# A change to a kernel

A Trainium2 kernel in raw Bass. Each change is traced through the code before it is run; then its result is given, and at the end why.

## The inputs

The reference program's inputs, by name, type and shape:

~~~text
x: float32 [8, 128, 512]
itok_B_1_7: int32 [8]
itok_Bx16_0_63: int32 [8, 16]
itok_B_207_1644: int32 [8]
L0_cond_weight: float32 [512, 512]
L0_cond_bias: float32 [512]
L0_cond_lora_a_weights: float32 [8, 16, 512]
L0_cond_lora_b_weights: float32 [8, 512, 16]
L0_cond_scaling_factors: float32 [8]
L0_attn_w_qkv: float32 [768, 512]
L0_attn_b_qkv: float32 [768]
L0_attn_w_dense: float32 [512, 512]
L0_attn_b_dense: float32 [512]
L0_cond2_Wq: float32 [4096, 512]
L0_cond2_Wk: float32 [1024, 512]
L0_cond2_Wv: float32 [1024, 512]
L0_cond2_Wo: float32 [512, 4096]
L0_cond2_q_norm_w: float32 [128]
L0_cond2_k_norm_w: float32 [128]
L0_cond2_k_cache: float32 [64, 32, 8, 128]
L0_cond2_v_cache: float32 [64, 32, 8, 128]
L0_ffn_W: float32 [512, 512]
L0_ffn_b: float32 [512]
L0_ffn_A: float32 [64, 512]
L0_ffn_B: float32 [512, 64]
L0_ffn_gate_w: float32 [4, 512]
L0_ffn_gate_b: float32 [4]
~~~

## The kernel

This version passes the check below. Parts that the changes do not touch are left out, as marked.

~~~python
from contextlib import ExitStack
import numpy as np
import concourse.bass as bass
from concourse import mybir
ALU = mybir.AluOpType
ACT = mybir.ActivationFunctionType
AX = mybir.AxisListType
F32 = mybir.dt.float32
F32R = mybir.dt.float32r
BF16 = mybir.dt.bfloat16
I32 = mybir.dt.int32
P = 128
B, S, D = 8, 128, 512
KT = D // P
H1, G1, D1 = 32, 8, 16
R1 = 16
C1 = 8
QKV1 = (H1 + 2 * G1) * D1
G, REP, HD = 8, 4, 128
PAGES, PSIZE, NPP = 64, 32, 16
L = PSIZE * NPP
LT = L // P
NT = LT + 1
QKV2 = (REP + 2) * HD
SCALE2 = 1.0 / float(np.sqrt(HD))
EPS = 1e-6
MASKED = -1e30
TWO_PI = (6.28125, 0.0019350051879882812, 3.019916050e-07)
RANKS = (8, 16, 32, 64)
MAXR, NR = 64, 4
W3 = D + NR + MAXR
def wait(eng, sem, value):
    if isinstance(value, int) and value <= 0:
        return
    eng.wait_ge(sem, value)
def hold(eng):
    eng.nop(nofuse=True)
def wide(ap, n):
    return ap.unsqueeze(2).broadcast_to([ap.shape[0], ap.shape[1], n])
def over(ap, n):
    return ap.unsqueeze(1).broadcast_to([ap.shape[0], n, ap.shape[1]])
def phase1(nc, t, x1t_h, x1t_l, ident, consts, raw, raw_in, x1_dram, kv_dram):
    with ExitStack() as ctx:
        sb = lambda n, s, d=F32: ctx.enter_context(nc.sbuf_tensor("a_" + n, s, d))
        sem = lambda n: ctx.enter_context(nc.semaphore("a_" + n))
        ps = ctx.enter_context(nc.psum_tensor("a_ps", [P, 8, 512], F32))
        SC, PT, CTX, M0, M1, M2 = (0, 1), (2, 3), 4, 5, 6, 7
        NQK = H1 + G1
# ... lines 49 to 99 left out
        def slots(eng, slot):
            slot(0)
            with eng.Fori(1, B - 1) as b:
                slot(b)
            slot(B - 1)
        def has_next(b):
            return not (isinstance(b, int) and b == B - 1)
        def has_last(b):
            return not (isinstance(b, int) and b == 0)
        block = ctx.enter_context(nc.Block())
        cond_weights = ((wc, "wc"), (b_cond, "b_cond"))
        qkv_weights = ((wq, "wq"), (b_qkv, "b_qkv"), (cos, "cos"), (sin, "sin"), (ident, "ident"))
        rest = ((blocks, "blocks"), (causal, "causal"), (wd, "wd"), (b_dense, "b_dense"))
        load_tables, table_angles, table_products, table_sines = tables(nc, ctx, t, consts)
        @block.sync
        def _(sp):
            sp.dma_start(adapters[:], t["adapters"]).then_inc(ids_in, 16)
            sp.dma_start(pages[:], t["pages"]).then_inc(ids_in, 16)
            def load(b):
                wait(sp, yt_ps, b)
                wait(sp, low_sb, b)
                sp.dma_start(xt[:], t["xt"][:, :, bass.ds(b, 1), :].rearrange("p k b s -> p k (b s)")).then_inc(xt_in, 16)
                a = sp.value_load(adapters[0:1, bass.ds(b, 1)], min_val=0, max_val=7)
                sp.dma_start(la[:], t["la"][bass.ds(a, 1)].rearrange("a (k p) r -> p (a k) r", p=P)).then_inc(xt_in, 16)
                sp.dma_start(lb[:], t["lb"][bass.ds(a, 1)].rearrange("a r o -> (a r) o")).then_inc(xt_in, 16)
                sp.dma_start(ls[:], t["ls"][bass.ds(a, 1)].rearrange("a r o -> (a r) o")).then_inc(xt_in, 16)
            def load_in(b):
                wait(sp, xb_sb, b)
                sp.dma_start(xin[:], t["x"][bass.ds(b, 1)].rearrange("b s d -> (b s) d")).then_inc(xin_in, 16)
            def store(b):
                sp.wait_ge(x1_sb, b + 1)
                sp.dma_start(x1_dram[bass.ds(b, 1)].rearrange("b s d -> (b s) d"), x1[:]).then_inc(x1_out, 16)
            def gather(b):
                for j in range(NPP):
                    page = sp.value_load(pages[0:1, bass.ds(b * NPP + j, 1)], min_val=0, max_val=PAGES - 1)
                    sp.dma_start(kv_dram[bass.ds(b, 1), :, j * PSIZE:(j + 1) * PSIZE].rearrange("b g s d -> (b g) (s d)"),
                                 t["kv"][bass.ds(page, 1)].rearrange("a g s d -> (a g) (s d)")).then_inc(gathered, 16)
# ... lines 137 to 143 left out
            def slot(b):
                if has_next(b):
                    load(b + 1)
                load_in(b)
                gather(b)
                if has_last(b):
                    store(b - 1)
# ... lines 151 to 155 left out
        def _(pe):
            def low_rank(a):
                pe.wait_ge(xt_in, 64 * (a + 1))
                wait(pe, xl_sb, a - 2)
                for k in range(KT):
                    mm = pe.matmul(ps[0:R1, M0, 0:P], la[:, k], xt[:, k], start=k == 0, stop=k == KT - 1)
                mm.then_inc(low_ps, 1)
# ... lines 163 to 189 left out
            def scores(b, c):
                if c == 0:
                    pe.wait_ge(qt_sb, b + 1)
                if c % 2 == 0:
                    pe.wait_ge(bd_sb, KT * b + c // 2 + 1)
                wait(pe, masked, 8 * b + c - 1)
                pe.matmul(ps[:, SC[c % 2], :], qt[:, c // 2], bd[:, c // 2, 4 * (c % 2):4 * (c % 2) + 4].rearrange("p j s -> p (j s)"),
                          start=True, stop=True).then_inc(sc_ps, 1)
            def turn_probs(b, c):
                pe.wait_ge(exp_done, 8 * b + c + 1)
                n = 4 * b + c // 2
                wait(pe, pt_sb[c % 2], n)
                for j in range(4):
                    mm = pe.transpose(ps[:, PT[c % 2], j * P:(j + 1) * P], pr[:, c % 2, j], ident[:])
                mm.then_inc(pt_ps, 1)
# ... lines 205 to 213 left out
            def turn_context(d):
                pe.wait_ge(cx_sb, d + 1)
                wait(pe, bd_sb, KT * (d + 2 if has_next(d) else d + 1))
                for k in range(KT):
                    mm = pe.transpose(ps[:, M2, k * P:(k + 1) * P], cx[:, k * P:(k + 1) * P], ident[:])
                mm.then_inc(cxt_ps, 1)
            def dense(d):
                pe.wait_ge(cxt_sb, d + 1)
                if has_next(d + 1) and has_next(d):
                    pe.wait_ge(low_sb, d + 3)
                wait(pe, xl_sb, d)
                for k in range(KT):
                    mm = pe.matmul(ps[:, M0, :], cxt[:, k], wd[:, k], start=k == 0, stop=k == KT - 1)
                mm.then_inc(de_ps, 1)
            def turn_x1(d):
                pe.wait_ge(x1_sb, d + 1)
                for k in range(KT):
                    mm = pe.transpose(ps[:, M0, k * P:(k + 1) * P], x1[:, k * P:(k + 1) * P], ident[:])
                mm.then_inc(xt_ps, 1)
            def slot(b):
                nxt, last = has_next(b), has_last(b)
                scores(b, 0)
                if last:
                    context(b - 1, 7)
                if nxt:
                    low_rank(b + 1)
                scores(b, 1)
                if nxt:
                    cond(b + 1)
                if last:
                    turn_context(b - 1)
                turn_probs(b, 0)
                scores(b, 2)
                turn_probs(b, 1)
                scores(b, 3)
                if last:
                    dense(b - 1)
                context(b, 0)
                turn_probs(b, 2)
                context(b, 1)
                scores(b, 4)
                if nxt:
                    project(b + 1)
                turn_probs(b, 3)
                context(b, 2)
                scores(b, 5)
                turn_probs(b, 4)
                context(b, 3)
                if last:
                    turn_x1(b - 1)
                scores(b, 6)
                turn_probs(b, 5)
                context(b, 4)
                scores(b, 7)
                if nxt:
                    turn(b + 1)
                turn_probs(b, 6)
                context(b, 5)
                context(b, 6)
                turn_probs(b, 7)
# ... lines 274 to 286 left out
        def _(act):
            def low_out(a):
                act.wait_ge(low_ps, a + 1)
                wait(act, yt_ps, a)
                act.activation(low[:], ps[0:R1, M0, 0:P], ACT.Copy, scale=ls[:, 0:1]).then_inc(low_sb, 1)
            def y_out(a):
                act.wait_ge(yt_ps, a + 1)
                wait(act, kv_ps, a)
                for o in range(KT):
                    op = act.activation(yt[:, o], ps[:, M1, o * P:(o + 1) * P], ACT.Identity, bias=b_cond[:, o:o + 1])
                op.then_inc(yt_sb, 1)
            def qt_out(a):
                act.wait_ge(qt_ps, a + 1)
                wait(act, sc_ps, 8 * a)
                act.activation(qt[:].rearrange("p k s -> p (k s)"), ps[:, M1, :], ACT.Copy).then_inc(qt_sb, 1)
            def exponent(b, c):
                act.wait_ge(bias_sb, 8 * b + c + 1)
                wait(act, pt_ps, 8 * b + c - 1)
                for j in range(4):
                    h = 4 * c + j
                    op = act.activation(pr[:, c % 2, j], sm[:, c % 2, j], ACT.Exp, bias=nb[:, h:h + 1],
                                        scale=1.0 / D1, accum_out=rs[:, h:h + 1])
                op.then_inc(exp_done, 1)
            def probs_out(b, c):
                act.wait_ge(pt_ps, 8 * b + c + 1)
                wait(act, pv_done, 8 * b + c - 1)
                act.activation(pt[:, c % 2].rearrange("p j s -> p (j s)"), ps[:, PT[c % 2], :], ACT.Copy).then_inc(pt_sb[1], 1)
            def context_out(d):
                act.wait_ge(cxt_ps, d + 1)
                wait(act, de_ps, d)
                act.activation(cxt[:].rearrange("p k s -> p (k s)"), ps[:, M2, :], ACT.Copy).then_inc(cxt_sb, 1)
            def x1_high(d):
                act.wait_ge(xt_ps, d + 1)
                act.activation(x1t_h[:, bass.ds(d, 1)].rearrange("p b k s -> p (b k s)"), ps[:, M0, :], ACT.Copy).then_inc(xh_sb, 1)
            def slot(b):
                nxt, last = has_next(b), has_last(b)
                exponent(b, 0)
                if nxt:
                    low_out(b + 1)
                exponent(b, 1)
                if nxt:
                    y_out(b + 1)
                if last:
                    context_out(b - 1)
                exponent(b, 2)
                probs_out(b, 1)
                exponent(b, 3)
                exponent(b, 4)
                probs_out(b, 3)
                exponent(b, 5)
                if last:
                    x1_high(b - 1)
                exponent(b, 6)
                probs_out(b, 5)
                if nxt:
                    qt_out(b + 1)
                exponent(b, 7)
                probs_out(b, 7)
            load_tables(act)
            low_out(0)
# ... lines 347 to 354 left out
        def _(dve):
            def qkv_out(a):
                dve.wait_ge(q_ps, a + 1)
                wait(dve, rope_ab, a)
                wait(dve, v_sb, a)
                dve.tensor_tensor(qkv[:, 0:D], ps[:, M2, :], b_qkv[:, 0:D], ALU.add)
                dve.wait_ge(kv_ps, a + 1)
                dve.tensor_tensor(qkv[:, D:], ps[:, M1, 0:QKV1 - D], b_qkv[:, D:], ALU.add).then_inc(qkv_sb, 1)
            def rope_sum(a):
                dve.wait_ge(rope_ab, a + 1)
                wait(dve, kt_ps, a)
                dve.tensor_tensor(qr[:], rope_a[:, 0:H1].rearrange("p h d -> p (h d)"),
                                  rope_b[:, 0:H1].rearrange("p h d -> p (h d)"), ALU.add)
                shape = [P, G1, 4, D1]
                dve.tensor_tensor(kr[:], rope_a[:, H1:].unsqueeze(2).broadcast_to(shape),
                                  rope_b[:, H1:].unsqueeze(2).broadcast_to(shape), ALU.add).then_inc(rope_done, 1)
            def keys_out(a, parts):
                dve.wait_ge(kt_ps, a + 1)
                wait(dve, sc_ps, 8 * a)
                for k in parts:
                    dve.tensor_tensor(bd[:, k], over(ps[:, M2, k * P:(k + 1) * P], 8), wide(blocks[:], P), ALU.mult).then_inc(bd_sb, 1)
            def mask(b, c):
                dve.wait_ge(sc_ps, 8 * b + c + 1)
                wait(dve, exp_done, 8 * b + c - 1)
                hold(dve)
                for j in range(4):
                    h = 4 * c + j
                    op = dve.tensor_tensor_reduce(sm[:, c % 2, j], ps[:, SC[c % 2], j * P:(j + 1) * P], causal[:], 1.0, MASKED,
                                                  ALU.add, ALU.max, mx[:, h:h + 1])
                op.then_inc(masked, 1)
                dve.wait_ge(masked, 8 * b + c + 1)
                dve.tensor_scalar(nb[:, 4 * c:4 * c + 4], mx[:, 4 * c:4 * c + 4], -1.0 / D1, None, ALU.mult).then_inc(bias_sb, 1)
            def probs_out(b, c):
                dve.wait_ge(pt_ps, 8 * b + c + 1)
                wait(dve, pv_done, 8 * b + c - 1)
                dve.tensor_copy(pt[:, c % 2].rearrange("p j s -> p (j s)"), ps[:, PT[c % 2], :]).then_inc(pt_sb[0], 1)
            def invert(b):
                dve.wait_ge(exp_done, 8 * (b + 1))
                wait(dve, cx_sb, b)
                dve.reciprocal(ri[:], rs[:]).then_inc(ri_sb, 1)
            def normalize(b):
                dve.wait_ge(ri_sb, b + 1)
                dve.wait_ge(pv_done, 8 * (b + 1))
                wait(dve, cxt_ps, b)
                dve.tensor_tensor(cx[:].rearrange("p (h d) -> p h d", d=D1), ps[:, CTX, :].rearrange("p (h d) -> p h d", d=D1),
                                  wide(ri[:], D1), ALU.mult).then_inc(cx_sb, 1)
            def residual(d):
                dve.wait_ge(de_ps, d + 1)
                dve.wait_ge(xb_sb, d + 1)
                wait(dve, xt_ps, d)
                wait(dve, x1_out, 16 * d)
                dve.tensor_tensor(x1[:], ps[:, M0, :], xb[:], ALU.add).then_inc(x1_sb, 1)
            def x1_rest(d):
                dve.wait_ge(xh_sb, d + 1)
                dve.tensor_tensor(x1t_l[:, bass.ds(d, 1)].rearrange("p b k s -> p (b k s)"), ps[:, M0, :],
                                  x1t_h[:, bass.ds(d, 1)].rearrange("p b k s -> p (b k s)"), ALU.subtract).then_inc(xl_sb, 1)
            def slot(b):
                nxt, last = has_next(b), has_last(b)
                mask(b, 0)
                if last:
                    normalize(b - 1)
                mask(b, 1)
                probs_out(b, 0)
                mask(b, 2)
                mask(b, 3)
                if last:
                    residual(b - 1)
                probs_out(b, 2)
                mask(b, 4)
                if nxt:
                    qkv_out(b + 1)
                mask(b, 5)
                probs_out(b, 4)
                mask(b, 6)
                if nxt:
                    rope_sum(b + 1)
                mask(b, 7)
                if last:
                    x1_rest(b - 1)
                if nxt:
                    keys_out(b + 1, range(1))
                probs_out(b, 6)
                if nxt:
                    keys_out(b + 1, range(1, KT))
                invert(b)
            table_angles(dve)
            dve.wait_ge(qkv_in, 16 * len(qkv_weights))
            qkv_out(0)
            table_products(dve)
            rope_sum(0)
            dve.wait_ge(rest_in, 16 * len(rest))
            keys_out(0, range(KT))
            slots(dve, slot)
            normalize(B - 1)
            residual(B - 1)
            x1_rest(B - 1)
        @block.gpsimd
        def _(pool):
            def rope(a):
                pool.wait_ge(qkv_sb, a + 1)
                wait(pool, rope_done, a)
                qk = qkv[:, 0:NQK * D1].rearrange("p (h d) -> p h d", d=D1)
                half = D1 // 2
                pool.tensor_tensor(rope_a[:], qk, over(cos[:], NQK), ALU.mult)
                pool.tensor_tensor(rope_b[:, :, 0:half], qk[:, :, half:], over(sin[:, 0:half], NQK), ALU.mult)
                pool.tensor_tensor(rope_b[:, :, half:], qk[:, :, 0:half], over(sin[:, half:], NQK), ALU.mult).then_inc(rope_ab, 1)
            def values(a):
                pool.wait_ge(qkv_sb, a + 1)
                wait(pool, pv_done, 8 * a)
                hold(pool)
                pool.tensor_copy(v[:].rearrange("p g d -> p (g d)"), qkv[:, NQK * D1:]).then_inc(v_sb, 1)
            def with_bias(b):
                pool.wait_ge(xin_in, 16 * (b + 1))
                wait(pool, x1_sb, b)
                pool.tensor_tensor(xb[:], xin[:], b_dense[:], ALU.add).then_inc(xb_sb, 1)
            def slot(b):
                with_bias(b)
                if has_next(b):
                    rope(b + 1)
                    values(b + 1)
            pool.wait_ge(qkv_in, 16 * len(qkv_weights))
            rope(0)
            values(0)
            pool.wait_ge(rest_in, 16 * len(rest))
            slots(pool, slot)
def tables(nc, ctx, t, consts):
    mask_row, mask_col, cw, sw = consts
    sb = lambda n, s, d=F32: ctx.enter_context(nc.sbuf_tensor("t_" + n, s, d))
    sem = lambda n: ctx.enter_context(nc.semaphore("t_" + n))
    lens = sb("lens", [P, B], I32)
    lenf = sb("lenf", [P, B])
    key_row = sb("key_row", [P, L])
    key_col = sb("key_col", [P, LT])
    token = sb("token", [P, 1])
    inv = sb("inv", [P, HD // 2])
    norms = sb("norms", [P, 2, HD])
    pos = sb("pos", [P, B])
    angle = sb("angle", [P, B, HD // 2])
    turns = sb("turns", [P, B, HD // 2])
    sine = sb("sine", [P, B, HD // 2])
    half_sine = sb("half_sine", [P, B, HD // 2])
    minus_sine = sb("minus_sine", [P, B, HD // 2])
    cosine = sb("cosine", [P, B, HD // 2])
    loaded, step, sines = sem("loaded"), sem("step"), sem("sines")
    loads = ((lens, "lens"), (token, "token"), (inv, "inv"), (key_col, "key_col"), (norms, "norms"), (key_row, "key_row"))
    def load_tables(act):
        for dst, name in loads:
            act.dma_start(dst[:], t[name]).then_inc(loaded, 16)
    done = [0]
    def then(dve, op):
        done[0] += 1
        op.then_inc(step, 1)
        dve.wait_ge(step, done[0])
    def table_angles(dve):
        dve.wait_ge(loaded, 16 * len(loads))
        then(dve, dve.tensor_copy(lenf[:], lens[:]))
        then(dve, dve.tensor_scalar(pos[:], lenf[:], token[:, 0:1], None, ALU.add))
        then(dve, dve.tensor_tensor(angle[:], wide(pos[:], HD // 2), over(inv[:], B), ALU.mult))
        then(dve, dve.tensor_scalar(turns[:], angle[:], 1.0 / (2 * np.pi), 12582912.0, ALU.mult, ALU.add))
        then(dve, dve.tensor_scalar(turns[:], turns[:], 12582912.0, None, ALU.subtract))
        for part in TWO_PI:
            then(dve, dve.scalar_tensor_tensor(out=angle[:], in0=turns[:], scalar=-part, in1=angle[:], op0=ALU.mult, op1=ALU.add))
        then(dve, dve.tensor_scalar(angle[:], angle[:], 3.1415925, -3.1415925, ALU.min, ALU.max))
        for b in range(B):
            dve.tensor_scalar(mask_row[:, b], key_row[:], lenf[:, b:b + 1], MASKED, ALU.is_ge, ALU.mult)
            dve.tensor_scalar(mask_col[:, b], key_col[:], lenf[:, b:b + 1], MASKED, ALU.is_ge, ALU.mult)
    def table_products(dve):
        dve.wait_ge(sines, 2)
        then(dve, dve.tensor_tensor(cosine[:], half_sine[:], half_sine[:], ALU.mult))
        then(dve, dve.tensor_scalar(cosine[:], cosine[:], -2.0, 1.0, ALU.mult, ALU.add))
        then(dve, dve.tensor_scalar(minus_sine[:], sine[:], -1.0, None, ALU.mult))
        then(dve, dve.tensor_scalar(norms[:, 0], norms[:, 0], SCALE2, None, ALU.mult))
        h = HD // 2
        for kind in range(2):
            lo, hi = norms[:, kind, 0:h], norms[:, kind, h:]
            dve.tensor_tensor(cw[:, :, kind, 0:h], cosine[:], over(lo, B), ALU.mult)
            dve.tensor_tensor(cw[:, :, kind, h:], cosine[:], over(hi, B), ALU.mult)
            dve.tensor_tensor(sw[:, :, kind, 0:h], minus_sine[:], over(hi, B), ALU.mult)
            dve.tensor_tensor(sw[:, :, kind, h:], sine[:], over(lo, B), ALU.mult)
    def table_sines(act):
        act.wait_ge(step, 9)
        act.activation(sine[:], angle[:], ACT.Sin).then_inc(sines, 1)
        act.activation(half_sine[:], angle[:], ACT.Sin, scale=0.5).then_inc(sines, 1)
    return load_tables, table_angles, table_products, table_sines
def phase2_consts(nc, ctx):
    sb = lambda n, s, d: ctx.enter_context(nc.sbuf_tensor(n, s, d))
    return (sb("mask_row", [P, B, L], BF16), sb("mask_col", [P, B, LT], F32),
            sb("cw", [P, B, 2, HD], F32), sb("sw", [P, B, 2, HD], F32))
class Item:
    def __init__(self, g, b):
        self.g, self.b = (g, b) if b < B else (g + 1, b - B)
        self.n = self.g * B + self.b
    def ahead(self, k):
        return Item(self.g, self.b + k)
    def before(self):
        if isinstance(self.n, int) and self.n == 0:
            return None
        return Item(self.g, self.b - 1) if self.b else Item(self.g - 1, B - 1)
    def exists(self):
        return not (isinstance(self.g, int) and self.g >= G)
def phase2(nc, t, x1t_h, x1t_l, ident, consts, raw, raw_in, w_h, w_l, hacc, kv_dram):
    mask_row, mask_col, cw, sw = consts
    with ExitStack() as ctx:
        sb = lambda n, s, d=F32: ctx.enter_context(nc.sbuf_tensor("b_" + n, s, d))
        sem = lambda n: ctx.enter_context(nc.semaphore("b_" + n))
        ps = ctx.enter_context(nc.psum_tensor("b_ps", [P, 8, 512], F32))
        MX, ST, OT, SM, PJQ, PJK = (0, 1), (2, 3), 4, 5, 6, 7
# ... lines 562 to 578 left out
        NP, NH = 4, 4
# ... lines 580 to 587 left out
        o_h, o_l = sb("o_h", [P, REP * P], F32R), sb("o_l", [P, REP * P], F32R)
        const_sb = sem("const_sb")
        wh_sb, wl_sb, cache_in = sem("wh_sb"), sem("wl_sb"), sem("cache_in")
        k_ps, q_ps, kc_ps, qt_ps, kn_ps = sem("k_ps"), sem("q_ps"), sem("kc_ps"), sem("qt_ps"), sem("kn_ps")
# ... lines 592 to 600 left out
        rinvh_sb, rinvl_sb, rdiagl_sb = sem("rinvh_sb"), sem("rinvl_sb"), sem("rdiagl_sb")
        on_sb, oh_sb, ol_sb, h_sb = sem("on_sb"), sem("oh_sb"), sem("ol_sb"), sem("h_sb")
        def slots(eng, slot):
            def head(g):
                for b in range(B):
                    slot(Item(g, b))
            head(0)
            with eng.Fori(1, G - 1) as g:
                head(g)
            head(G - 1)
        def flat(ap):
            return ap.rearrange("p a b -> p (a b)")
        def width_of(g, c):
            if isinstance(g, int) and g == G:
                return W3
            return QKV2 if c < KT else D
        block = ctx.enter_context(nc.Block())
        @block.sync
        def _(sp):
            def chunk(g, c):
                i = 8 * g + c
                wait(sp, wl_sb, i - KT + 1)
                if isinstance(g, int) and g == G:
                    src = t["w3"][c:c + 1]
                else:
                    src = t["w2"][bass.ds(g, 1), c] if c < KT else t["wo2"][bass.ds(g, 1), c - KT]
                sp.dma_start(raw[:, c % KT, 0:src.shape[-1]], src.rearrange("g p n -> (g p) n")).then_inc(raw_in[c % KT], 16)
            def rows(m):
                wait(sp, kc_ps, m.n)
                wait(sp, vcl_sb, m.n)
                src = kv_dram[m.b, bass.ds(m.g, 1)].rearrange("g (t p) d -> p (g t) d", p=P)
                sp.dma_start(cache[:], src).then_inc(cache_in, 16)
            def slot(m):
                if m.ahead(2).exists():
                    rows(m.ahead(2))
                if m.b == 3:
                    for c in range(KT):
                        chunk(m.g + 1, c)
                if m.b == 7 and m.ahead(1).exists():
                    for c in range(KT, 2 * KT):
                        chunk(m.g + 1, c)
# ... lines 642 to 647 left out
        def _(pe):
            def three(out, lhs, rhs, start=True, stop=True):
                pe.matmul(out, lhs[0], rhs[0], start=start, stop=False)
                pe.matmul(out, lhs[0], rhs[1], start=False, stop=False)
                return pe.matmul(out, lhs[1], rhs[0], start=False, stop=stop)
            def project(m, bank, cols, done):
                for k in range(KT):
                    if m.b == 0:
                        pe.wait_ge(wl_sb, 8 * m.g + k + 1)
                    mm = three(ps[:, bank, 0:cols.stop - cols.start], (x1t_h[:, m.b, k], x1t_l[:, m.b, k]),
                               (w_h[:, k, cols], w_l[:, k, cols]), k == 0, k == KT - 1)
                mm.then_inc(done, 1)
            def project_kv(m):
                wait(pe, knl_sb, m.n)
                project(m, PJK, slice(REP * HD, QKV2), k_ps)
            def project_q(m):
                wait(pe, qtl_sb, m.n)
                project(m, PJQ, slice(0, REP * HD), q_ps)
            def turn_cache(m):
                pe.wait_ge(cache_in, 16 * (m.n + 1))
                pe.wait_ge(tq_sb, m.n + 1)
                pe.wait_ge(vnl_sb, m.n + 1)
                for i in range(LT):
                    mm = pe.transpose(ps[:, PJK, i * P:(i + 1) * P], cache[:, i, 0:HD], ident[:])
                mm.then_inc(kc_ps, 1)
            def turn_q(m):
                pe.wait_ge(rope_sb, m.n + 1)
                for h in range(REP):
                    mm = pe.transpose(ps[:, PJQ, h * P:(h + 1) * P], ra[:, h], ident[:])
                mm.then_inc(qt_ps, 1)
            def turn_new(m):
                pe.wait_ge(kcl_sb, m.n + 1)
                pe.transpose(ps[:, PJK, 0:P], ra[:, REP], ident[:]).then_inc(kn_ps, 1)
            def row_scores(m, i):
# ... lines 682 to 687 left out
                if i < REP:
                    mm = pe.matmul(ps[:, bank, :], qt_h[:, k, i * P:(i + 1) * P], kt_h[:, k, 0:L], start=True, stop=True)
                else:
                    for h in range(REP):
                        mm = pe.matmul(ps[:, bank, h * P:(h + 1) * P], qt_h[:, k, h * P:(h + 1) * P], kt_h[:, k, L:],
# ... lines 693 to 699 left out
                    pe.wait_ge(qtl_sb, m.n + 1)
                    pe.wait_ge(knl_sb, m.n + 1)
                wait(pe, exp_sb, NT * m.n + i - 1)
                pe.matmul(bank, minus_ones[:], flat(diag[:]), start=True, stop=False)
                tile = slice(i * P, (i + 1) * P)
                three(bank, (kt_h[:, k, tile], kt_l[:, k, tile]), (qt_h[:, k], qt_l[:, k]), False).then_inc(st_ps, 1)
            def values(m, i):
                k, j = m.b % 2, (NT * m.b + i) % NH
                if i == 0:
                    wait(pe, oraw_sb, m.n)
                    pe.wait_ge(vcl_sb, m.n + 1)
                pe.wait_ge(pl_sb, NT * m.n + i + 1)
                v = (v_h[:, k, i], v_l[:, k, i]) if i < LT else (vn_h[:, m.b % 4], vn_l[:, m.b % 4])
                three(ps[:, OT, :], v, (p_h[:, j], p_l[:, j]), i == 0, i == LT).then_inc(pv_ps, 1)
            def sums(m):
                pe.wait_ge(psum_sb, LT * (m.n + 1))
                wait(pe, h_sb, m.n)
                for h in range(REP):
                    mm = pe.matmul(ps[:, SM, h:h + 1], psum[:, h * P:(h + 1) * P], ones[:], start=True, stop=True)
                mm.then_inc(sum_ps, 1)
            def spread(m):
                pe.wait_ge(rdiag_sb, m.n + 1)
                pe.wait_ge(rdiagl_sb, m.n + 1)
                pe.matmul(ps[:, SM, :], ones_r[:], flat(rdiag_h[:]), start=True, stop=False)
                pe.matmul(ps[:, SM, :], ones_r[:], flat(rdiag_l[:]), start=False, stop=True).then_inc(spread_ps, 1)
            def out_product(m):
                pe.wait_ge(ol_sb, m.n + 1)
                pe.wait_ge(wl_sb, 8 * (m.g + 1))
                for h in range(REP):
                    tile = slice(h * P, (h + 1) * P)
                    mm = three(ps[:, SM, :], (o_h[:, tile], o_l[:, tile]), (wo_h[:, h], wo_l[:, h]), h == 0, h == REP - 1)
                mm.then_inc(wo_ps, 1)
            def slot(m):
                one, two, last = m.ahead(1), m.ahead(2), m.before()
                scores(m, 0)
                scores(m, 1)
                if one.exists():
                    turn_cache(one)
                scores(m, 2)
                if last:
                    spread(last)
                values(m, 0)
                if one.exists():
                    turn_q(one)
                    turn_new(one)
                scores(m, 3)
                values(m, 1)
                if one.exists():
                    row_scores(one, 0)
                    row_scores(one, 1)
                scores(m, 4)
                values(m, 2)
                if last:
                    out_product(last)
                if one.exists():
                    row_scores(one, 2)
                if one.exists():
                    row_scores(one, 3)
                if two.exists():
                    project_q(two)
                if one.exists():
                    row_scores(one, 4)
                if two.exists():
                    project_kv(two)
                values(m, 3)
                values(m, 4)
                sums(m)
            pe.wait_ge(const_sb, 5)
            zero, one = Item(0, 0), Item(0, 1)
            project_q(zero)
            project_kv(zero)
            turn_cache(zero)
            turn_q(zero)
            turn_new(zero)
            project_q(one)
            project_kv(one)
            for i in range(NT):
                row_scores(zero, i)
            slots(pe, slot)
            spread(Item(G - 1, B - 1))
            out_product(Item(G - 1, B - 1))
        @block.scalar
        def _(act):
            def weights(g, cs):
                for c in cs:
                    i = 8 * g + c
                    act.wait_ge(raw_in[c % KT], 16 * (2 * g + c // KT + 1))
                    if c == 0:
                        wait(act, q_ps, 8 * g)
                    if c == KT:
                        wait(act, wo_ps, 8 * g)
                    width = width_of(g, c)
                    dst = w_h[:, c, 0:width] if c < KT else wo_h[:, c - KT]
                    act.activation(dst, raw[:, c % KT, 0:width], ACT.Copy).then_inc(wh_sb, 1)
            def new_kv(m):
                act.wait_ge(k_ps, m.n + 1)
                act.activation(tq[:, REP], ps[:, PJK, 0:HD], ACT.Square, accum_out=ss[:, REP:REP + 1]).then_inc(sq_sb, 1)
                wait(act, pv_ps, NT * (m.n - 3))
                act.activation(vn_h[:, m.b % 4], ps[:, PJK, HD:2 * HD], ACT.Copy).then_inc(vnh_sb, 1)
            def squares(m):
                act.wait_ge(q_ps, m.n + 1)
                wait(act, rstd_sb, m.n)
                wait(act, rb_sb, m.n)
                wait(act, rab_sb, m.n)
                for h in range(REP):
                    act.activation(tq[:, h], ps[:, PJQ, h * P:(h + 1) * P], ACT.Square, accum_out=ss[:, h:h + 1])
            def normalize(m):
                act.wait_ge(rstd_sb, m.n + 1)
                act.wait_ge(vnl_sb, m.n + 1)
                act.activation(tq[:, REP], ps[:, PJK, 0:HD], ACT.Copy, scale=rstd[:, REP:REP + 1])
                for h in range(REP):
                    op = act.activation(tq[:, h], ps[:, PJQ, h * P:(h + 1) * P], ACT.Copy, scale=rstd[:, h:h + 1])
                op.then_inc(tq_sb, 1)
            def cache_keys(m):
                act.wait_ge(kc_ps, m.n + 1)
                wait(act, st_ps, NT * (m.n - 1))
                act.activation(kt_h[:, m.b % 2, 0:L], ps[:, PJK, :], ACT.Copy).then_inc(kch_sb, 1)
            def cache_values(m):
                act.wait_ge(cache_in, 16 * (m.n + 1))
                wait(act, pv_ps, NT * (m.n - 1))
                act.activation(v_h[:, m.b % 2], cache[:, :, HD:], ACT.Copy).then_inc(vch_sb, 1)
            def queries(m):
                act.wait_ge(qt_ps, m.n + 1)
                act.activation(qt_h[:, m.b % 2], ps[:, PJQ, :], ACT.Copy).then_inc(qth_sb, 1)
            def new_keys(m):
                act.wait_ge(kn_ps, m.n + 1)
                act.activation(kt_h[:, m.b % 2, L:], ps[:, PJK, 0:P], ACT.Copy).then_inc(knh_sb, 1)
            def exponent(m, i):
                s = NT * m.b + i
                act.wait_ge(st_ps, NT * m.n + i + 1)
                wait(act, pl_sb, NT * m.n + i + 1 - NP)
                before = LT * m.n + i if i == 4 else LT * (m.n - 1) + i + 1
                before = LT * m.n + 1 if i == 4 else before
                wait(act, psum_sb, before)
                bias = mask_col[:, m.b, i:i + 1] if i < LT else 0.0
                act.activation(pf[:, s % NP], ps[:, ST[s % 2], :], ACT.Exp, bias=bias).then_inc(exp_sb, 1)
            def high(m, i):
                s = NT * m.b + i
                act.wait_ge(exp_sb, NT * m.n + i + 1)
                wait(act, pv_ps, NT * m.n + i + 1 - NH)
                act.activation(p_h[:, s % NH], pf[:, s % NP], ACT.Copy).then_inc(ph_sb, 1)
            def output_raw(m):
                act.wait_ge(pv_ps, NT * (m.n + 1))
                wait(act, ol_sb, m.n)
                act.activation(on[:], ps[:, OT, :], ACT.Copy).then_inc(oraw_sb, 1)
            def output(m):
                act.wait_ge(on_sb, m.n + 1)
                wait(act, wo_ps, m.n)
                act.activation(o_h[:], on[:], ACT.Copy).then_inc(oh_sb, 1)
            def slot(m):
                one, two = m.ahead(1), m.ahead(2)
                exponent(m, 0)
                high(m, 0)
                exponent(m, 1)
                if one.exists():
                    cache_keys(one)
                high(m, 1)
                exponent(m, 2)
                high(m, 2)
                if one.exists():
                    queries(one)
                    new_keys(one)
                if m.before():
                    output(m.before())
                exponent(m, 3)
                high(m, 3)
                if one.exists():
                    cache_values(one)
                if m.b == 6:
                    weights(m.g + 1, range(KT))
                exponent(m, 4)
                high(m, 4)
                if m.b == 0:
                    weights(m.g, range(KT, 2 * KT))
                if two.exists():
                    squares(two)
                    new_kv(two)
                output_raw(m)
                if two.exists():
                    normalize(two)
# ... lines 880 to 894 left out
        def _(dve):
            def weights(g, cs):
                for c in cs:
                    dve.wait_ge(wh_sb, 8 * g + c + 1)
                    width = width_of(g, c)
                    h, l = (w_h[:, c, 0:width], w_l[:, c, 0:width]) if c < KT else (wo_h[:, c - KT], wo_l[:, c - KT])
                    dve.tensor_tensor(l, raw[:, c % KT, 0:width], h, ALU.subtract).then_inc(wl_sb, 1)
            def new_values(m):
                dve.wait_ge(vnh_sb, m.n + 1)
                dve.tensor_tensor(vn_l[:, m.b % 4], ps[:, PJK, HD:2 * HD], vn_h[:, m.b % 4], ALU.subtract).then_inc(vnl_sb, 1)
            def cache_keys(m):
                dve.wait_ge(kch_sb, m.n + 1)
                dve.tensor_tensor(kt_l[:, m.b % 2, 0:L], ps[:, PJK, :], kt_h[:, m.b % 2, 0:L], ALU.subtract).then_inc(kcl_sb, 1)
            def rope_swapped(m):
                dve.wait_ge(tq_sb, m.n + 1)
                wait(dve, rope_sb, m.n)
                h = HD // 2
                for x, kind in ((slice(0, REP), 0), (slice(REP, REP + 1), 1)):
                    n = x.stop - x.start
                    dve.tensor_tensor(rb[:, x, 0:h], tq[:, x, h:], over(sw[:, m.b, kind, 0:h], n), ALU.mult)
                    op = dve.tensor_tensor(rb[:, x, h:], tq[:, x, 0:h], over(sw[:, m.b, kind, h:], n), ALU.mult)
                op.then_inc(rb_sb, 1)
            def rope(m):
                dve.wait_ge(rab_sb, m.n + 1)
                dve.wait_ge(rb_sb, m.n + 1)
                dve.tensor_tensor(ra[:], ra[:], rb[:], ALU.add).then_inc(rope_sb, 1)
            def queries(m):
                dve.wait_ge(qth_sb, m.n + 1)
                dve.tensor_tensor(qt_l[:, m.b % 2], ps[:, PJQ, :], qt_h[:, m.b % 2], ALU.subtract).then_inc(qtl_sb, 1)
            def new_keys(m):
                dve.wait_ge(knh_sb, m.n + 1)
                dve.tensor_tensor(kt_l[:, m.b % 2, L:], ps[:, PJK, 0:P], kt_h[:, m.b % 2, L:], ALU.subtract).then_inc(knl_sb, 1)
            def maxima(m, i):
                s = NT * m.b + i
                dve.wait_ge(mx_ps, NT * m.n + i + 1)
                bank = MX[s % 2]
                if i < REP:
                    wait(dve, mx_sb, NT * m.n + i - (1 if i else 2))
                    hold(dve)
                    dve.tensor_tensor_reduce(unread[:, i % 2], ps[:, bank, :], mask_row[:, m.b], 1.0, MASKED, ALU.add, ALU.max,
                                             m_old[:, i:i + 1]).then_inc(mx_sb, 1)
                else:
                    dve.tensor_reduce(m_new[:], ps[:, bank, :].rearrange("p (h s) -> p h s", h=REP), AX.X, ALU.max).then_inc(mx_sb, 1)
            def diagonal(m):
                dve.wait_ge(mx_sb, NT * (m.n + 1))
                dve.tensor_tensor(m_all[:], m_old[:], m_new[:], ALU.max).then_inc(mall_sb, 1)
                dve.wait_ge(mall_sb, m.n + 1)
                wait(dve, st_ps, NT * m.n)
                dve.tensor_tensor(diag[:], over(ident[:], REP), wide(m_all[:], P), ALU.mult).then_inc(diag_sb, 1)
            def low(m, i):
                s = NT * m.b + i
                dve.wait_ge(ph_sb, NT * m.n + i + 1)
                dve.tensor_tensor(p_l[:, s % NH], pf[:, s % NP], p_h[:, s % NH], ALU.subtract).then_inc(pl_sb, 1)
            def invert(m):
                dve.wait_ge(sum_ps, m.n + 1)
                wait(dve, rdiag_sb, m.n)
                wait(dve, spread_ps, m.n)
                dve.reciprocal(rinv[:], ps[:, SM, 0:REP]).then_inc(rinv_sb, 1)
                dve.wait_ge(rinv_sb, m.n + 1)
                dve.tensor_copy(rinv_h[:], rinv[:]).then_inc(rinvh_sb, 1)
                dve.wait_ge(rinvh_sb, m.n + 1)
                dve.tensor_tensor(rinv_l[:], rinv[:], rinv_h[:], ALU.subtract).then_inc(rinvl_sb, 1)
                dve.wait_ge(rinvl_sb, m.n + 1)
                dve.tensor_tensor(rdiag_l[:], over(ident[:], REP), wide(rinv_l[:], P), ALU.mult).then_inc(rdiagl_sb, 1)
            def divide(m):
                dve.wait_ge(spread_ps, m.n + 1)
                dve.wait_ge(oraw_sb, m.n + 1)
                wait(dve, ol_sb, m.n)
                dve.tensor_tensor(on[:], ps[:, SM, :], on[:], ALU.mult).then_inc(on_sb, 1)
            def output(m):
                dve.wait_ge(oh_sb, m.n + 1)
                dve.tensor_tensor(o_l[:], on[:], o_h[:], ALU.subtract).then_inc(ol_sb, 1)
            def accumulate(m):
                dve.wait_ge(wo_ps, m.n + 1)
                if not isinstance(m.n, int) or m.n:
                    wait(dve, h_sb, m.n)
                else:
                    dve.wait_ge(const_sb, 4)
                dve.tensor_tensor(hacc[:, m.b], ps[:, SM, :], hacc[:, m.b], ALU.add).then_inc(h_sb, 1)
            def slot(m):
                one, two, last = m.ahead(1), m.ahead(2), m.before()
                if last:
                    invert(last)
                if one.exists():
                    rope_swapped(one)
                low(m, 0)
                if one.exists():
                    rope(one)
                    cache_keys(one)
                low(m, 1)
                if last:
                    divide(last)
                low(m, 2)
                if one.exists():
                    queries(one)
                    new_keys(one)
                if last:
                    output(last)
                if one.exists():
                    maxima(one, 0)
                low(m, 3)
                if one.exists():
                    maxima(one, 1)
                if m.b == 6:
                    weights(m.g + 1, range(KT))
                if last:
                    accumulate(last)
                if one.exists():
                    maxima(one, 2)
                low(m, 4)
                if m.b == 0:
                    weights(m.g, range(KT, 2 * KT))
                if one.exists():
                    maxima(one, 3)
                    maxima(one, 4)
                    diagonal(one)
                if two.exists():
                    new_values(two)
            dve.memset(ones[:], 1.0).then_inc(const_sb, 1)
            dve.memset(hacc[:], 0.0).then_inc(const_sb, 1)
            dve.memset(minus_ones[:].bitcast(F32), -1.0).then_inc(const_sb, 1)
            dve.memset(ones_r[:].bitcast(F32), 1.0).then_inc(const_sb, 1)
            zero, one = Item(0, 0), Item(0, 1)
            weights(0, range(KT))
            new_values(zero)
            rope_swapped(zero)
            cache_keys(zero)
            rope(zero)
            queries(zero)
            new_keys(zero)
            new_values(one)
            for i in range(NT):
                maxima(zero, i)
            diagonal(zero)
            slots(dve, slot)
            last = Item(G - 1, B - 1)
            invert(last)
            divide(last)
            output(last)
            accumulate(last)
        @block.gpsimd
        def _(pool):
            def rms(m):
                pool.wait_ge(sq_sb, m.n + 1)
                wait(pool, tq_sb, m.n)
                hold(pool)
                pool.tensor_scalar(rstd[:], ss[:], 1.0 / HD, EPS, ALU.mult, ALU.add).then_inc(ms_sb, 1)
                pool.wait_ge(ms_sb, m.n + 1)
                pool.tensor_tensor(rstd[:], rstd[:], half[:], ALU.pow).then_inc(rstd_sb, 1)
            def rope(m):
                pool.wait_ge(tq_sb, m.n + 1)
                wait(pool, kn_ps, m.n)
                pool.tensor_tensor(ra[:, 0:REP], tq[:, 0:REP], over(cw[:, m.b, 0], REP), ALU.mult)
                pool.tensor_tensor(ra[:, REP], tq[:, REP], cw[:, m.b, 1], ALU.mult).then_inc(rab_sb, 1)
            def inverses(m):
                pool.wait_ge(rinvh_sb, m.n + 1)
                wait(pool, spread_ps, m.n)
                pool.tensor_tensor(rdiag_h[:], over(ident[:], REP), wide(rinv_h[:], P), ALU.mult).then_inc(rdiag_sb, 1)
            def cache_values(m):
                pool.wait_ge(vch_sb, m.n + 1)
                pool.tensor_tensor(v_l[:, m.b % 2], cache[:, :, HD:], v_h[:, m.b % 2], ALU.subtract).then_inc(vcl_sb, 1)
            def add(m, i):
                s = NT * m.b + i
                pool.wait_ge(exp_sb, NT * m.n + i + 1)
                if i == 1:
                    wait(pool, sum_ps, m.n)
                    first = pf[:, (s - 1) % NP]
                else:
                    pool.wait_ge(psum_sb, LT * m.n + i - 1)
                    first = psum[:]
                pool.tensor_tensor(psum[:], first, pf[:, s % NP], ALU.add).then_inc(psum_sb, 1)
            def slot(m):
                one, two, last = m.ahead(1), m.ahead(2), m.before()
                if last:
                    inverses(last)
                if one.exists():
                    rope(one)
                add(m, 1)
                add(m, 2)
                add(m, 3)
                if one.exists():
                    cache_values(one)
                add(m, 4)
                if two.exists():
                    rms(two)
            pool.memset(half[:], -0.5).then_inc(const_sb, 1)
            pool.wait_ge(const_sb, 5)
            zero, one = Item(0, 0), Item(0, 1)
            rms(zero)
            rope(zero)
            cache_values(zero)
            rms(one)
            slots(pool, slot)
            inverses(Item(G - 1, B - 1))
def phase3(nc, t, ident, w_h, w_l, hacc, x1_dram, out):
    with ExitStack() as ctx:
        sb = lambda n, s, d=F32: ctx.enter_context(nc.sbuf_tensor("c_" + n, s, d))
        sem = lambda n: ctx.enter_context(nc.semaphore("c_" + n))
        ps = ctx.enter_context(nc.psum_tensor("c_ps", [P, 8, 512], F32))
        HT, F, GL, LO = (0, 1), (2, 3), (4, 5), (6, 7)
        NX = NR + MAXR
        bt = sb("bt", [MAXR, D])
        b_ffn = sb("b_ffn", [P, D])
        b_gate = sb("b_gate", [P, NR])
        first = sb("first", [P, NR])
        most = sb("most", [P, MAXR])
        x1 = sb("x1", [P, B, D])
        ht_h, ht_l = sb("ht_h", [P, 2, KT, P], F32R), sb("ht_l", [P, 2, KT, P], F32R)
        sc = sb("sc", [P, 2, NR])
        top = sb("top", [P, 2])
        weight = sb("weight", [P, 2, NR])
        expert = sb("expert", [P, 2])
        low = sb("low", [P, 2, MAXR])
        lowt = sb("lowt", [MAXR, 2, P])
        y = sb("y", [P, 2, D])
        weights_in, x1_in, stored = sem("weights_in"), sem("x1_in"), [sem("stored0"), sem("stored1")]
        ht_ps, hth_sb, htl_sb, gl_ps, f_ps = sem("ht_ps"), sem("hth_sb"), sem("htl_sb"), sem("gl_ps"), sem("f_ps")
        sc_sb, top_sb, weight_sb = sem("sc_sb"), sem("top_sb"), sem("weight_sb")
        expert_sb, low_sb = sem("expert_sb"), sem("low_sb")
        lowt_ps, lowt_sb, xb_sb, y_sb = sem("lowt_ps"), sem("lowt_sb"), sem("xb_sb"), sem("y_sb")
        def flat(ap):
            return ap.rearrange("p a b -> p (a b)")
        block = ctx.enter_context(nc.Block())
        weights = ((bt, "bt"), (b_gate, "b_gate"), (first, "first"), (most, "most"), (b_ffn, "b_ffn"))
        @block.sync
        def _(sp):
            for dst, name in weights:
                sp.dma_start(dst[:], t[name]).then_inc(weights_in, 16)
            sp.dma_start(x1[:], x1_dram.rearrange("b s d -> s b d")).then_inc(x1_in, 16)
            for b in range(B):
                sp.wait_ge(y_sb, b + 1)
                sp.dma_start(out[b], y[:, b % 2]).then_inc(stored[b % 2], 16)
            for k in range(2):
                sp.wait_ge(stored[k], 16 * (B // 2))
        @block.tensor
        def _(pe):
            def turn(b):
                wait(pe, htl_sb, b - 1)
                for i in range(KT):
                    mm = pe.transpose(ps[:, HT[b % 2], i * P:(i + 1) * P], hacc[:, b, i * P:(i + 1) * P], ident[:])
                mm.then_inc(ht_ps, 1)
            def product(bank, b, cols, closed):
                h, l = (ht_h[:, b % 2], ht_l[:, b % 2])
                for i in range(KT):
                    pe.matmul(bank, h[:, i], w_h[:, i, cols], start=i == 0, stop=False)
                    pe.matmul(bank, h[:, i], w_l[:, i, cols], start=False, stop=False)
                    mm = pe.matmul(bank, l[:, i], w_h[:, i, cols], start=False, stop=closed and i == KT - 1)
                return mm
            def gate(b):
                pe.wait_ge(htl_sb, b + 1)
                wait(pe, low_sb, b - 1)
                product(ps[:, GL[b % 2], 0:NX], b, slice(D, W3), True).then_inc(gl_ps, 1)
            def ffn(b):
                wait(pe, y_sb, b - 1)
                product(ps[:, F[b % 2], :], b, slice(0, D), False)
            def low_rank(b):
                k = b % 2
                pe.wait_ge(low_sb, b + 1)
                wait(pe, lowt_sb, b - 1)
                pe.transpose(ps[0:MAXR, LO[k], 0:P], low[:, k], ident[:]).then_inc(lowt_ps, 1)
            def add_low_rank(b):
                pe.wait_ge(lowt_sb, b + 1)
                pe.matmul(ps[:, F[b % 2], :], lowt[:, b % 2], bt[:], start=False, stop=True).then_inc(f_ps, 1)
# ... lines 1158 to 1172 left out
            def h_out(b):
                act.wait_ge(ht_ps, b + 1)
                wait(act, f_ps, b - 1)
                act.activation(flat(ht_h[:, b % 2]), ps[:, HT[b % 2], :], ACT.Copy).then_inc(hth_sb, 1)
# ... lines 1177 to 1184 left out
        def _(dve):
            def h_rest(b):
                dve.wait_ge(hth_sb, b + 1)
                dve.tensor_tensor(flat(ht_l[:, b % 2]), ps[:, HT[b % 2], :], flat(ht_h[:, b % 2]), ALU.subtract).then_inc(htl_sb, 1)
            h_rest(0)
            dve.wait_ge(weights_in, 16 * len(weights))
            for b in range(B):
                k = b % 2
                dve.wait_ge(gl_ps, b + 1)
                dve.tensor_tensor(sc[:, k], ps[:, GL[k], 0:NR], b_gate[:], ALU.add).then_inc(sc_sb, 1)
                dve.wait_ge(sc_sb, b + 1)
                dve.tensor_reduce(top[:, k:k + 1], sc[:, k], AX.X, ALU.max).then_inc(top_sb, 1)
# ... lines 1197 to 1209 left out
                wait(dve, stored[k], 16 * (b // 2))
                dve.tensor_tensor(y[:, k], ps[:, F[k], :], x1[:, b], ALU.add).then_inc(y_sb, 1)
        @block.gpsimd
        def _(pool):
            pool.wait_ge(weights_in, 16 * len(weights))
            pool.wait_ge(x1_in, 16)
            for b in range(B):
                pool.tensor_tensor(x1[:, b], x1[:, b], b_ffn[:], ALU.add).then_inc(xb_sb, 1)
def build_program(nc, t, out):
    x1_dram = nc.dram_tensor("x1", [B, S, D], F32).ap()
    kv_dram = nc.dram_tensor("kv_of_batch", [B, G, L, 2 * HD], F32).ap()
    with ExitStack() as ctx:
        sb = lambda n, s, d=F32: ctx.enter_context(nc.sbuf_tensor(n, s, d))
        ident = sb("ident", [P, P])
        raw = sb("raw", [P, KT, QKV2])
        raw_in = [ctx.enter_context(nc.semaphore(f"raw_in{c}")) for c in range(KT)]
        with ExitStack() as inner:
            sb2 = lambda n, s, d: inner.enter_context(nc.sbuf_tensor(n, s, d))
# ... lines 1228 to 1230 left out
            phase1(nc, t, x1t_h, x1t_l, ident, consts, raw, raw_in, x1_dram, kv_dram)
            hacc = sb2("hacc", [P, B, D], F32)
            w_h = sb2("w_h", [P, KT, QKV2], F32R)
            w_l = sb2("w_l", [P, KT, QKV2], F32R)
            phase2(nc, t, x1t_h, x1t_l, ident, consts, raw, raw_in, w_h, w_l, hacc, kv_dram)
            phase3(nc, t, ident, w_h, w_l, hacc, x1_dram, out)
def host_arrays(**i):
    f = lambda a: np.ascontiguousarray(a)
# ... lines 1239 to 1250 left out
    def by_kind(w):
        w = w.reshape(G1, 6, D1, *w.shape[1:])
        return np.concatenate([w[:, 0:4].reshape(H1 * D1, *w.shape[3:]), w[:, 4].reshape(G1 * D1, *w.shape[3:]),
                               w[:, 5].reshape(G1 * D1, *w.shape[3:])])
# ... lines 1255 to 1284 left out
def kernel(**inputs):
# ... lines 1286 to 1289 left out
    t = {name: nc.dram_tensor(f"in_{name}", a.shape, mybir.dt.from_np(a.dtype), kind="ExternalInput").ap()
         for name, a in arrays.items()}
    out = nc.dram_tensor("out", [B, S, D], F32, kind="ExternalOutput").ap()
# ... lines 1293 to 1296 left out
~~~

## The check

Each version is built for the chip and then run in the instruction-level simulator with its race detector on. The run must end, and the outputs must be finite and agree with the reference within bounds. A version can fail by a data race, a semaphore race, a deadlock, NaN or inf, wrong values, a read of memory that it has not written, or a refusal by the build. The simulator fills memory that was never written with NaN and refuses most reads of bytes that still belong to an earlier tile.

## Change 1, to the kernel above

~~~diff
--- before.py
+++ after.py
@@ -429,13 +429,11 @@
                 if nxt:
                     rope_sum(b + 1)
                 mask(b, 7)
-                if last:
-                    x1_rest(b - 1)
-                if nxt:
-                    keys_out(b + 1, range(1))
                 probs_out(b, 6)
                 if nxt:
-                    keys_out(b + 1, range(1, KT))
+                    keys_out(b + 1, range(KT))
+                if last:
+                    x1_rest(b - 1)
                 invert(b)
             table_angles(dve)
             dve.wait_ge(qkv_in, 16 * len(qkv_weights))
@@ -764,7 +762,7 @@
                 values(m, 3)
                 values(m, 4)
                 sums(m)
-            pe.wait_ge(const_sb, 5)
+            pe.wait_ge(const_sb, 4)
             zero, one = Item(0, 0), Item(0, 1)
             project_q(zero)
             project_kv(zero)
@@ -966,11 +964,11 @@
                 dve.tensor_tensor(o_l[:], on[:], o_h[:], ALU.subtract).then_inc(ol_sb, 1)
             def accumulate(m):
                 dve.wait_ge(wo_ps, m.n + 1)
-                if not isinstance(m.n, int) or m.n:
+                if isinstance(m.g, int) and m.g == 0:
+                    dve.tensor_copy(hacc[:, m.b], ps[:, SM, :]).then_inc(h_sb, 1)
+                else:
                     wait(dve, h_sb, m.n)
-                else:
-                    dve.wait_ge(const_sb, 4)
-                dve.tensor_tensor(hacc[:, m.b], ps[:, SM, :], hacc[:, m.b], ALU.add).then_inc(h_sb, 1)
+                    dve.tensor_tensor(hacc[:, m.b], ps[:, SM, :], hacc[:, m.b], ALU.add).then_inc(h_sb, 1)
             def slot(m):
                 one, two, last = m.ahead(1), m.ahead(2), m.before()
                 if last:
@@ -1011,7 +1009,6 @@
                 if two.exists():
                     new_values(two)
             dve.memset(ones[:], 1.0).then_inc(const_sb, 1)
-            dve.memset(hacc[:], 0.0).then_inc(const_sb, 1)
             dve.memset(minus_ones[:].bitcast(F32), -1.0).then_inc(const_sb, 1)
             dve.memset(ones_r[:].bitcast(F32), 1.0).then_inc(const_sb, 1)
             zero, one = Item(0, 0), Item(0, 1)
@@ -1078,7 +1075,7 @@
                 if two.exists():
                     rms(two)
             pool.memset(half[:], -0.5).then_inc(const_sb, 1)
-            pool.wait_ge(const_sb, 5)
+            pool.wait_ge(const_sb, 4)
             zero, one = Item(0, 0), Item(0, 1)
             rms(zero)
             rope(zero)
~~~

### Trace

1. The hunks, in the diff's order.
 (a) Phase 1, `slot` on DVE: `x1_rest(b - 1)` moves behind `probs_out(b, 6)` and `keys_out`, and the two `keys_out` calls become one. 2-hunk
 (b) Phase 2, PE: the `const_sb` wait goes from 5 to 4.
 (c) `accumulate`: for an integer `m.g` of 0, a `tensor_copy` from bank SM (5) into `hacc[:, m.b]`; otherwise the add, behind `wait(dve, h_sb, m.n)`. The `const_sb` 4 wait goes.
 (d) The `hacc` memset and its increment are removed.
 (e) Pool: the `const_sb` wait goes from 5 to 4.

2. Hunk (a), bank M0. Could PE overwrite M0 before the later `x1_rest` has read it? The next writers are `low_rank(a)`, with `wait(pe, xl_sb, a - 2)`, and `dense(d)`, with `wait(pe, xl_sb, d)`. In slot b=3, `low_rank(4)` needs `xl_sb` >= 2. The increments come from `x1_rest(0)` in slot 1 and `x1_rest(1)` in slot 2, so both reads have completed. `dense(2)` in slot 3 also needs 2. `x1_rest(2)` runs at the end of slot 3, and the next M0 writer, `low_rank(5)` in slot 4, needs 3. In slot 7 there is no `low_rank`; `dense(6)` needs 6, and `x1_rest(5)` in slot 6 brings 6. In the tail `dense(7)` needs 7, supplied by `x1_rest(6)` in slot 7. ACT's `x1_high` reads M0 first, and `x1_rest` waits `xh_sb` d + 1, so the two readers of the bank are ordered. The counts depend on which call increments, not on its place in the slot.

3. Hunk (a), cycles. Does DVE now wait for something that PE issues only after an `xl_sb` or `bd_sb` increment further down DVE's queue? Slot b=3: `probs_out(3, 6)` needs `pt_ps` >= 31 and `pv_done` >= 29. `turn_probs(3, 6)` needs `exp_done` 31, which follows `mask(3, 6)`, and `pt_sb[0]` >= 15, which `probs_out(3, 4)` brings. `context(3, 4)` is issued ahead of it. `keys_out(4, ...)` needs `kt_ps` >= 5 from `turn(4)`, issued ahead of `turn_probs(3, 6)`, and `sc_ps` >= 32 from `scores(3, 7)`. The body of `turn` is left out; the banks read after it are M1 and M2, not M0.
 `x1_rest(2)` needs `xh_sb` >= 3. That comes from `x1_high(2)`, after `turn_x1(2)`, after `residual(2)`, which is earlier in DVE's slot 3.
 PE's slot 4 then needs `bd_sb` 17 for `scores(4, 0)`, which `keys_out(4)` provides. `context(3, 6)` needs `probs_out(3, 6)`, which now comes sooner. No printed wait closes a loop.

4. Hunk (a), M2 and neighbours. `turn_context(d)` waits `bd_sb` for KT*(d + 2): in slot 4, d=3 and the value is 20, so all four parts of `keys_out(4)` are done. `invert(b)` now follows `x1_rest`; it reads `rs` and writes `ri`, neither of which `x1_rest` touches. In slot 0 `last` is false, and in slot 7 `nxt` is false; both shapes trace cleanly.

5. Hunks (b), (d), (e). Increments on `const_sb` in the printed code: DVE memsets of `ones`, `minus_ones` and `ones_r` give 3, and Pool's `half` gives 1, total 4. PE and Pool wait for 4, the full total, so no subset of increments satisfies the wait early. Some ACT and SP lines of phase 2 are left out, so a wait there cannot be seen. `accumulate` drops its wait for 4, which had guarded `hacc`; what guards `hacc` now is hunk (c).

6. Hunk (c), the operand. `dve.tensor_copy(hacc[:, m.b], ps[:, SM, :])` is one PSUM fp32 input of 512 elements into SBUF fp32 of 512. The Trainium skill's PSUM page lets VectorE read PSUM, so it is legal. `wo_ps` m.n + 1 orders it after the matmuls, and `h_sb` still rises once per item, which `sums` uses through `wait(pe, h_sb, m.n)`.

7. Hunk (c), which items take the copy. Is each of `hacc[:, 0]` to `hacc[:, 7]` written before it is added to? `accumulate` is called on `last = m.before()`, one item behind.
 `slots` first runs `head(0)` with integer g=0 and b = 0..7.
 - Slot (0,0): n = 0, `before()` is None, no call.
 - Slot (0,1): `Item(0, 0)`, g an integer 0, copy into column 0.
 - Slot (0,4): `Item(0, 3)`, copy into column 3.
 - Slot (0,7): `Item(0, 6)`, copy into column 6.
 Column 7 belongs to `Item(0, 7)`, whose `accumulate` is not in `head(0)`; it falls in the first slot of the next head.

8. The next head is `with eng.Fori(1, G - 1) as g: head(g)`, a runtime loop over g = 1, 2 whose body is emitted once. There g is a loop value, not a Python integer, which is why `before` tests `isinstance(self.n, int)`. In slot (g,0), `self.b` is 0, so `before()` returns `Item(self.g - 1, B - 1)`. Its `g` is the loop value minus 1, not an `int`. The test `isinstance(m.g, int) and m.g == 0` is false, so the emitted instruction is the add: `dve.tensor_tensor(hacc[:, m.b], ps[:, SM, :], hacc[:, m.b], ALU.add)` with `m.b` = 7.
 On the first trip g=1 and the item is (0,7). `wait(dve, h_sb, m.n)` asks for 7, which the copies of columns 0..6 have reached, so the add proceeds and reads `hacc[:, 7]`.

9. Who wrote `hacc[:, 7]` by then? The memset `dve.memset(hacc[:], 0.0)` is gone, the seven copies touched columns 0..6, and no other printed line writes `hacc`. `hacc` is allocated in `build_program` after `phase1` returns, so its bytes are either phase 1 leftovers or untouched memory. The add reads 512 fp32 values per partition that this tensor never received.
 Other columns: slot (g,1) on the first trip adds `Item(1, 0)` to column 0, which holds its copy. The last head, g=3, starts with `Item(2, 7)`, an integer 2, and adds correctly. Column 7 alone is wrong, and phase 3's `turn(7)` would transpose it.

10. Weighing. Hunk (a) and the `const_sb` counts hold in the printed lines. The certain fault on every schedule is the add of item (0,7), emitted in the loop body, into column 7 that has no first write. It is met in phase 2 at slot (1,0), as a read of bytes never written or of phase 1's bytes. The forecast is a failure by an uninitialised read.

Verdict before the run: it reads memory that it has not written, or goes out of bounds (chance of passing: 3 in 100).

### Result

The version read memory that it had not written, or went out of bounds.

~~~text
RuntimeError: Attempt to read data for sbuf tensor hacc (id: 66) accessed memory that's potentially conflicting with
  - a_wq (line 44, 
~~~

## Trying a fix

Steps 7 to 9 found it: the refused read of `hacc` (id 66) is the add into column 7, and the cut message's `a_wq` (line 44) is the phase 1 leftover. One column needs a first write; zeroing it keeps the loop intact.

~~~diff
--- before.py
+++ after.py
@@ -763,5 +763,5 @@
                 values(m, 4)
                 sums(m)
-            pe.wait_ge(const_sb, 4)
+            pe.wait_ge(const_sb, 5)
             zero, one = Item(0, 0), Item(0, 1)
             project_q(zero)
@@ -1010,4 +1010,5 @@
                     new_values(two)
             dve.memset(ones[:], 1.0).then_inc(const_sb, 1)
+            dve.memset(hacc[:, B - 1], 0.0).then_inc(const_sb, 1)
             dve.memset(minus_ones[:].bitcast(F32), -1.0).then_inc(const_sb, 1)
             dve.memset(ones_r[:].bitcast(F32), 1.0).then_inc(const_sb, 1)
@@ -1076,5 +1077,5 @@
                     rms(two)
             pool.memset(half[:], -0.5).then_inc(const_sb, 1)
-            pool.wait_ge(const_sb, 4)
+            pool.wait_ge(const_sb, 5)
             zero, one = Item(0, 0), Item(0, 1)
             rms(zero)
~~~

Column 7 is zeroed before the add of item (0,7), and columns 0 to 6 keep their copies. `const_sb` again totals 5; PE waits for 5 before any matmul, so `wo_ps` carries the memset's completion to the add. No space is added. The remaining risk is a fault of the moved `x1_rest` that the refusal hid, or a detector that wants a direct wait between the memset and the add; both look small. Chance of passing: 90 in 100.

The patched version passed the check.

The pass bears out that column 7 was the one column without a first write, and that no direct wait between the memset and the add is needed. By the code, PE's wait for 5 orders them through `wo_ps`; the run does not test that wait alone, since Pool waits for 5 too. The patched version was not run on a chip. The patch cures the fault. It gives up one column's share of the memset removal and the lower `const_sb` total. Hunk (a) passed together with the rest.

## Why change 1 failed

Rule, from the code: every column of `hacc` needs a write under that name before its first read. Before the change `dve.memset(hacc[:], 0.0)` gave all eight columns that write, and adding onto zero was right whichever head an item's `accumulate` fell in.

On a chip (not run) the code has column 7 start from stale phase 1 bytes, so one batch's output would be wrong: harm, and not only the checker's objection.

The trace in hindsight. The forecast before the first run was right, and steps 7 to 9 decided it. Two steps carry a false count, though the conclusion does not rest on it: step 8's loop over "g = 1, 2" and step 9's last head "g=3" starting with `Item(2, 7)`. `G` is 8, so `eng.Fori(1, G - 1)` runs g = 1 to 6, and the last head is g=7, which starts with `Item(6, 7)`. Step 9 left open "phase 1 leftovers or untouched memory"; the message settles it as phase 1's bytes. Step 3's remark that `context(3, 6)` needs `probs_out(3, 6)` and its account of `turn` rest on left-out lines, and step 5's account of the `const_sb` waits covers only the printed ones, as it says. The failing run stopped at the read; the patched version keeps hunk (a)'s reordering and passed, and no second fault showed.

To carry over. When a clearing memset is replaced by a first-trip copy chosen by a Python test, list which item reaches each column first, including items handled one slot late inside a runtime loop, where the index is no longer an `int`.
